# Second edge product of the GINE layers: 64-row matmul pairs into two PSUM banks, with the bias preset and message multiply re-laid to match

A Trainium2 kernel in raw Bass, reviewed for correctness before it was run.

## The reference

~~~python
import numpy as np
import jax
import jax.numpy as jnp
def _softmax(x, axis=-1):
    return jax.nn.softmax(x, axis=axis)
def _gelu(x):
    return jax.nn.gelu(x, approximate=True)
def _silu(x):
    return jax.nn.silu(x)
def _sigmoid(x):
    return jax.nn.sigmoid(x)
def _layernorm(x, axis=-1, eps=1e-05):
    m = jnp.mean(x, axis=axis, keepdims=True)
    v = jnp.var(x, axis=axis, keepdims=True)
    return (x - m) / jnp.sqrt(v + eps)
def _scatter_add(tgt, idx, src, axis=0):
    return tgt.at[idx].add(src)
def _segment_sum(src, seg, n):
    return jax.ops.segment_sum(src, seg, n)
kernel_name = 'mk_gnn_preln_d2_gnn_r32_a006a5'
def setup_inputs(seed: int=0):
    np.random.seed(seed)
    _w = jnp.asarray
    def _rec_inputs():
        import jax
        import jax.numpy as jnp
        _gk = jax.random.key(seed)
        x = -0.000202 + 1 * jax.random.normal(jax.random.fold_in(_gk, 1), (3125, 64), jnp.float32)
        _s = jax.random.randint(jax.random.fold_in(_gk, 2), (50000,), 0, 3125, jnp.int32)
        _d = jax.random.randint(jax.random.fold_in(_gk, 3), (50000,), 0, 3125, jnp.int32)
        _loop = jnp.arange(3125, dtype=jnp.int32)
        src = jnp.concatenate([_s, _d, _loop])
        dst = jnp.concatenate([_d, _s, _loop])
        _o = jnp.argsort(dst, stable=True)
        src = src[_o]
        dst = dst[_o]
        edge_attr_32 = 0.000196303 + 1.00016 * jax.random.normal(jax.random.fold_in(_gk, 11), (103125, 32), jnp.float32)
        return (x, src, dst, edge_attr_32)
    x, src, dst, edge_attr_32 = _rec_inputs()
    def _L0_gnn_setup():
        import jax, jax.numpy as jnp
        import numpy as np
        N = 3125
        E = 25000
        F_IN = 64
        F_OUT = 64
        H = 4
        HOPS = 2
        NEG_SLOPE = 0.2
        def _segment_softmax(scores, dst, num_segments):
            m = jax.ops.segment_max(scores, dst, num_segments=num_segments)
            m = jnp.where(jnp.isneginf(m), 0.0, m)
            ex = jnp.exp(scores - m[dst])
            den = jax.ops.segment_sum(ex, dst, num_segments=num_segments)
            return ex / jnp.maximum(den[dst], 1e-16)
        def _multi_head_attention(x, src, dst, W_att, a_src, a_dst):
            h = jnp.einsum('ni,hio->nho', x, W_att)
            e = jnp.einsum('eho,ho->eh', h[src], a_src) + jnp.einsum('eho,ho->eh', h[dst], a_dst)
            e = jax.nn.leaky_relu(e, NEG_SLOPE)
            alpha = _segment_softmax(e, dst, N)
            msg = alpha[:, :, None] * h[src]
            out = jax.ops.segment_sum(msg, dst, num_segments=N)
            return out.mean(axis=1)
        def _gf(x, src, dst, num_hops):
            ones = jnp.ones((src.shape[0],), x.dtype)
            deg = jax.ops.segment_sum(ones, dst, num_segments=N)
            deg = jnp.maximum(deg, 1.0)[:, None]
            h = x
            for _ in range(num_hops):
                h = jax.ops.segment_sum(h[src], dst, num_segments=N) / deg
            return h
        key = jax.random.key(seed)
        ks = jax.random.split(key, 9)
        node_features = jax.random.normal(ks[0], (N, F_IN), jnp.float32)
        edge_index = jax.random.randint(ks[1], (2, E), 0, N, dtype=jnp.int64)
        s_in = 1.0 / np.sqrt(F_IN)
        s_out = 1.0 / np.sqrt(F_OUT)
        W_att = jax.random.normal(ks[2], (H, F_IN, F_OUT), jnp.float32) * s_in
        a_src = jax.random.normal(ks[3], (H, F_OUT), jnp.float32) * s_out
        a_dst = jax.random.normal(ks[4], (H, F_OUT), jnp.float32) * s_out
        W_g = jax.random.normal(ks[5], (F_IN, F_OUT), jnp.float32) * s_in
        b_g = jnp.zeros((F_OUT,), jnp.float32)
        W_w = jax.random.normal(ks[6], (2 * F_OUT, F_OUT), jnp.float32) * (1.0 / np.sqrt(2 * F_OUT))
        b_w = jnp.zeros((F_OUT,), jnp.float32)
        return {'node_features': node_features, 'edge_index': edge_index, 'W_att': W_att, 'a_src': a_src, 'a_dst': a_dst, 'W_g': W_g, 'b_g': b_g, 'W_w': W_w, 'b_w': b_w}
    _L0_gnn_all = _L0_gnn_setup()
    _L0_gnn_in = {k: v for k, v in _L0_gnn_all.items() if k in ('W_att', 'a_src', 'a_dst', 'W_g', 'b_g', 'W_w', 'b_w')}
    del _L0_gnn_all
    def _L1_gnn_setup():
        import jax, jax.numpy as jnp
        import numpy as np
        N, D, E, ED, L = (3125, 64, 25000, 32, 5)
        LN_EPS = 1e-05
        def _leaky(x):
            return jax.nn.leaky_relu(x, negative_slope=0.1)
        key = jax.random.key(seed)
        ks = jax.random.split(key, 16)
        s = 0.05
        return {'x': jax.random.normal(ks[0], (N, D), dtype=jnp.float32), 'edge_index': jax.random.randint(ks[1], (2, E), 0, N, dtype=jnp.int64), 'edge_attr': jax.random.normal(ks[2], (E, ED), dtype=jnp.float32), 'W1': jax.random.normal(ks[3], (L, D, 2 * D), dtype=jnp.float32) * s, 'b1': jnp.zeros((L, 2 * D), dtype=jnp.float32), 'W2': jax.random.normal(ks[4], (L, 2 * D, D), dtype=jnp.float32) * s, 'b2': jnp.zeros((L, D), dtype=jnp.float32), 'We1': jax.random.normal(ks[5], (L, ED, D), dtype=jnp.float32) * s, 'be1': jnp.zeros((L, D), dtype=jnp.float32), 'We2': jax.random.normal(ks[6], (L, D, D), dtype=jnp.float32) * s, 'be2': jnp.zeros((L, D), dtype=jnp.float32), 'res_w': jnp.ones((L,), dtype=jnp.float32), 'dot_scale': jnp.ones((L,), dtype=jnp.float32), 'ln_g': jnp.ones((L, D), dtype=jnp.float32), 'ln_b': jnp.zeros((L, D), dtype=jnp.float32)}
    _L1_gnn_all = _L1_gnn_setup()
    _L1_gnn_in = {k: v for k, v in _L1_gnn_all.items() if k in ('W1', 'b1', 'W2', 'b2', 'We1', 'be1', 'We2', 'be2', 'res_w', 'dot_scale', 'ln_g', 'ln_b')}
    del _L1_gnn_all
    return {'x': x, 'src': src, 'dst': dst, 'edge_attr_32': edge_attr_32, 'L0_gnn_W_att': _L0_gnn_in['W_att'], 'L0_gnn_a_src': _L0_gnn_in['a_src'], 'L0_gnn_a_dst': _L0_gnn_in['a_dst'], 'L0_gnn_W_g': _L0_gnn_in['W_g'], 'L0_gnn_b_g': _L0_gnn_in['b_g'], 'L0_gnn_W_w': _L0_gnn_in['W_w'], 'L0_gnn_b_w': _L0_gnn_in['b_w'], 'L1_gnn_W1': _L1_gnn_in['W1'], 'L1_gnn_b1': _L1_gnn_in['b1'], 'L1_gnn_W2': _L1_gnn_in['W2'], 'L1_gnn_b2': _L1_gnn_in['b2'], 'L1_gnn_We1': _L1_gnn_in['We1'], 'L1_gnn_be1': _L1_gnn_in['be1'], 'L1_gnn_We2': _L1_gnn_in['We2'], 'L1_gnn_be2': _L1_gnn_in['be2'], 'L1_gnn_res_w': _L1_gnn_in['res_w'], 'L1_gnn_dot_scale': _L1_gnn_in['dot_scale'], 'L1_gnn_ln_g': _L1_gnn_in['ln_g'], 'L1_gnn_ln_b': _L1_gnn_in['ln_b']}
def reference(x, src, dst, edge_attr_32, L0_gnn_W_att, L0_gnn_a_src, L0_gnn_a_dst, L0_gnn_W_g, L0_gnn_b_g, L0_gnn_W_w, L0_gnn_b_w, L1_gnn_W1, L1_gnn_b1, L1_gnn_W2, L1_gnn_b2, L1_gnn_We1, L1_gnn_be1, L1_gnn_We2, L1_gnn_be2, L1_gnn_res_w, L1_gnn_dot_scale, L1_gnn_ln_g, L1_gnn_ln_b):
    import jax
    import jax.numpy as jnp
    def _L0_gnn_ref(node_features, edge_index, W_att, a_src, a_dst, W_g, b_g, W_w, b_w):
        import jax, jax.numpy as jnp
        import numpy as np
        N = 3125
        E = 25000
        F_IN = 64
        F_OUT = 64
        H = 4
        HOPS = 2
        NEG_SLOPE = 0.2
        def _segment_softmax(scores, dst, num_segments):
            m = jax.ops.segment_max(scores, dst, num_segments=num_segments)
            m = jnp.where(jnp.isneginf(m), 0.0, m)
            ex = jnp.exp(scores - m[dst])
            den = jax.ops.segment_sum(ex, dst, num_segments=num_segments)
            return ex / jnp.maximum(den[dst], 1e-16)
        def _multi_head_attention(x, src, dst, W_att, a_src, a_dst):
            h = jnp.einsum('ni,hio->nho', x, W_att)
            e = jnp.einsum('eho,ho->eh', h[src], a_src) + jnp.einsum('eho,ho->eh', h[dst], a_dst)
            e = jax.nn.leaky_relu(e, NEG_SLOPE)
            alpha = _segment_softmax(e, dst, N)
            msg = alpha[:, :, None] * h[src]
            out = jax.ops.segment_sum(msg, dst, num_segments=N)
            return out.mean(axis=1)
        def _gf(x, src, dst, num_hops):
            ones = jnp.ones((src.shape[0],), x.dtype)
            deg = jax.ops.segment_sum(ones, dst, num_segments=N)
            deg = jnp.maximum(deg, 1.0)[:, None]
            h = x
            for _ in range(num_hops):
                h = jax.ops.segment_sum(h[src], dst, num_segments=N) / deg
            return h
        src, dst = (edge_index[0], edge_index[1])
        local = _multi_head_attention(node_features, src, dst, W_att, a_src, a_dst)
        glob = _gf(node_features, src, dst, HOPS)
        glob = glob @ W_g + b_g
        cat = jnp.concatenate([local, glob], axis=-1)
        return cat @ W_w + b_w
    def _L1_gnn_ref(x, edge_index, edge_attr, W1, b1, W2, b2, We1, be1, We2, be2, res_w, dot_scale, ln_g, ln_b):
        import jax, jax.numpy as jnp
        import numpy as np
        N, D, E, ED, L = (3125, 64, 25000, 32, 5)
        LN_EPS = 1e-05
        def _leaky(x):
            return jax.nn.leaky_relu(x, negative_slope=0.1)
        src, dst = (edge_index[0], edge_index[1])
        n = x.shape[0]
        for l in range(W1.shape[0]):
            h = _leaky(x @ W1[l] + b1[l]) @ W2[l] + b2[l]
            e = _leaky(edge_attr @ We1[l] + be1[l]) @ We2[l] + be2[l]
            msg = h[src] * e * dot_scale[l]
            agg = jax.ops.segment_sum(msg, dst, num_segments=n)
            out = x + agg * res_w[l]
            mu = jnp.mean(out, axis=-1, keepdims=True)
            var = jnp.mean(jnp.square(out - mu), axis=-1, keepdims=True)
            x = (out - mu) * jax.lax.rsqrt(var + LN_EPS) * ln_g[l] + ln_b[l]
        return x
    edge_index = jnp.stack([src, dst])
    h = jnp.maximum(_layernorm(x, axis=-1), 0.0)
    x = x + _L0_gnn_ref(h, edge_index, L0_gnn_W_att, L0_gnn_a_src, L0_gnn_a_dst, L0_gnn_W_g, L0_gnn_b_g, L0_gnn_W_w, L0_gnn_b_w)
    h = jnp.maximum(_layernorm(x, axis=-1), 0.0)
    x = x + _L1_gnn_ref(h, edge_index, edge_attr_32, L1_gnn_W1, L1_gnn_b1, L1_gnn_W2, L1_gnn_b2, L1_gnn_We1, L1_gnn_be1, L1_gnn_We2, L1_gnn_be2, L1_gnn_res_w, L1_gnn_dot_scale, L1_gnn_ln_g, L1_gnn_ln_b)
    return x
_drawn_inputs = setup_inputs
def setup_inputs(seed=0):
    import zlib
    import numpy as np
    out = dict(_drawn_inputs(seed))
    spreads = {'L0_gnn_b_g': (0.0, 0.1),
     'L0_gnn_b_w': (0.0, 0.1),
     'L1_gnn_b1': (0.0, 0.1),
     'L1_gnn_b2': (0.0, 0.1),
     'L1_gnn_be1': (0.0, 0.1),
     'L1_gnn_be2': (0.0, 0.1),
     'L1_gnn_res_w': (1.0, 0.2),
     'L1_gnn_dot_scale': (1.0, 0.2),
     'L1_gnn_ln_g': (1.0, 0.2),
     'L1_gnn_ln_b': (0.0, 0.1)}
    factors = {'L0_gnn_a_src': 2.911, 'L0_gnn_a_dst': 8.0}
    for name, (base, spread) in spreads.items():
        noise = np.random.default_rng([zlib.crc32(name.encode()), seed]).standard_normal(out[name].shape)
        drawn = base * np.exp(spread * noise) if base else spread * noise
        out[name] = jnp.asarray(drawn.astype(out[name].dtype))
    for name, factor in factors.items():
        out[name] = (out[name] * factor).astype(out[name].dtype)
    return out
~~~

## The kernel before

This version gave wrong values:

~~~text
output 0 (3125, 64): relative error 3.755e-02 (under 2e-2 is asked for); farthest at (982, 62): 3.7593560218811035 for 1.449925422668457
~~~

Parts that the change does not touch are left out, as marked.

~~~python
from contextlib import ExitStack
import numpy as np
import concourse.bass as bass
from concourse import mybir
from concourse.alu_op_type import AluOpType as ALU
ACT = mybir.ActivationFunctionType
AX = mybir.AxisListType
F32 = mybir.dt.float32
BF16 = mybir.dt.bfloat16
F16 = mybir.dt.float16
I32 = mybir.dt.int32
P = 128
N, F, E, ED = 3125, 64, 103125, 32
H, L = 4, 5
F2 = 2 * F
K = 8
SL = 4
T = -(-E // (P * K)) * K
EP = P * T
CH = T // K
LOOPS = CH // SL - 1
FULL = LOOPS * SL
LAST = E - (P - 1) * T
ON_ACT = 4
KPE = (2, 3)
KMAX = max(KPE)
WIDE = sum(KPE) * P
PE_COLS = CH * KMAX
PIECES = 4
NJ = 25
NJA = 20
HOT = 2 * NJA * WIDE // 2
PAIRS = (5 * CH + 1) // 2
LH = 1
# ... lines 35 to 38 left out
NQ = N // NJ
GJ = 5
NG = NJ // GJ
W1R = F + H
W2R = 2 * F + 1
WH = F + 1
WG = F + H * WH
BIG = 1.0e38
MID = N // 2
NEG = 0.2
LEAK = 0.1
EPS = 1e-5
# ... lines 51 to 53 left out
CN = C_B1 + 1
CE = P
CW = CN + CE
# ... lines 57 to 68 left out
def build(nc, x, src, dst, attr, W_att, a_src, a_dst, W_g, b_g, W_w, b_w, W1, b1, W2, b2, We1, be1, We2, be2,
          res_w, dot_scale, ln_g, ln_b, out):
    ctx = ExitStack()
    with ctx:
        def sb(name, shape, dt=F32):
            return ctx.enter_context(nc.sbuf_tensor(name, shape, dt))
        def sem(name):
            return ctx.enter_context(nc.semaphore(name))
        def dram(name, shape, dt=F32):
            return nc.dram_tensor(name, shape, dt, kind="Internal").ap()
# ... lines 79 to 238 left out
        psum = ctx.enter_context(nc.psum_tensor("psum", [P, 8, 512], F32))
# ... lines 240 to 272 left out
            "xT_ps", "xT_sb", "y_ps", "y_sb", "h_ps", "h_sb", "table_out"))
        gg_ready = [sem(f"gg_ready{s}") for s in range(SL)]
        act_ready = [sem(f"act_ready{s}") for s in range(SL)]
        at_ps, at_sb, ya_ps, ya_sb, e_ready, edge_steps = (sem(n) for n in (
            "at_ps", "at_sb", "ya_ps", "ya_sb", "e_ready", "edge_steps"))
        e1_zero, e1_in, bc_used = sem("e1_zero"), sem("e1_in"), sem("bc_used")
        be_leak_set, ya_z = sem("be_leak_set"), sem("ya_z")
        hot1_done, found1_ps, sum1_done, parts1_ready, left_steps = (sem(n) for n in (
            "hot1_done", "found1_ps", "sum1_done", "parts1_ready", "left_steps"))
        away_set, hot1_act = sem("away_set"), sem("hot1_act")
        src1_in = [sem(f"src1_in{b}") for b in range(2)]
        rowsg_out = [sem(f"rowsg_out{s}") for s in range(SL)]
        nat_in = [sem(f"nat_in{b}") for b in range(2)]
        act_out = [[sem(f"act_out{a}{b}") for b in range(2)] for a in ("_hop", "_gat")]
        mask_set, rows_ready = sem("mask_set"), sem("rows_ready")
        src_cols_set, src_T_ps, src_T_sb, pe_src_out = (sem(n) for n in (
            "src_cols_set", "src_T_ps", "src_T_sb", "pe_src_out"))
        src_in = [sem(f"src_in{b}") for b in range(2)]
        found_ps, hot_done, parts_ready, node_id_set = (sem(n) for n in (
            "found_ps", "hot_done", "parts_ready", "node_id_set"))
        cg_ready, cg_used = sem("cg_ready"), sem("cg_used")
        early_set = sem("early_set")
        be_set = sem("be_set")
        out_ready, out_done = sem("out_ready"), sem("out_done")
        def chunk_rows(rows, c, width):
            return rows[0:EP, :].rearrange("(p t) w -> p t w", p=P)[:, bass.ds(c * K, K), 0:width]
        def uses(s, n=SL):
            return len(range(s, CH, n))
        def node_rows(table):
            return table.rearrange("(q j) w -> q j w", j=NJ)
        def hot_at(pair, j):
            b = pair % 2
            return hot_a[:, b, j, :] if j < NJA else hot_b[b][:, j - NJA, :]
        def msgg(n):
            return psum[:, n % 2, :].rearrange("p (f k) -> p f k", k=K)
        def found(n):
            b = n % 2
            return psum[:, 4 + b:6 + b, :].rearrange("p b n -> p (b n)").rearrange("p (m n) -> p m n", n=2 * P)[:, 0:KPE[b], 0:3 * F]
        def found1(c):
            return psum[:, 3 + 3 * (c % 2), 0:K1 * 3 * W1R].rearrange("p (m n) -> p m n", n=3 * W1R)
        def halves(g):
            return (g + 1) * LH if g < CH else CH * LH + (g - CH + 1) * (L - LH)
        def ya(n):
            if n < CH * LH:
                return psum[:, n % 3, :].rearrange("p (u n) -> p u n", u=2)
            i = (n - CH * LH) % (L - LH)
            return psum[:, i % 2 * 2:i % 2 * 2 + 2, i // 2 * 2 * P:(i // 2 + 1) * 2 * P]
        def in_halves(v):
            return v.rearrange("p (u n) -> p u n", u=2)
        def nth(g, i):
            return halves(g - 1) + i
        def pass_of(g):
            return (0, g, attr_nat, attr_c, act_ring1[:, g % 2], e1_hop, 0, LH) if g < CH else \
                (1, g - CH, attr2_nat, attr2_c, act_ring2[:, (g - CH) % 2], e1_gat, LH, L - LH)
        def tail_at(g):
            return psum[0:NQ, (4, 5, 6, 1, 4)[g], 0:GJ * F]
        def sum_done(n):
            return 5 * n + 1
        def msg_done(n):
            return 5 * n + 2
        def carry_done(n):
            return 5 * n + 3
        def run_done(n):
            return 5 * n + 5
        def grp(g):
            return slice(g * GJ, (g + 1) * GJ)
        block = ctx.enter_context(nc.Block())
        @block.sync
        def _(sp):
# ... lines 342 to 357 left out
            sp.wait_ge(consts_set, 2)
            half = ed_edges[0:EP, :].rearrange("(p a t) h -> p a (t h)", p=P, a=2)
            for a in range(2):
                sp.dma_start(half[:, a, :], zeros[:, :]).then_inc(ed_zeroed, 16)
            for rows, width in ((rows1, F), (rows2, WG), (rowsg, F)):
                sp.dma_start(rows[EP:EP + 1, :], zeros[0:1, 0:width]).then_inc(ed_zeroed, 16)
# ... lines 364 to 403 left out
            def load_cols1(pair):
# ... lines 405 to 408 left out
                for d in range(2):
                    at = (2 * pair + d) % CH * KMAX
                    of = pe_src[at + KMAX - K1:at + KMAX, :].rearrange("m e -> (m e)")
                    sp.dma_start(src_row1[:, pair % 2, d * K1 * P:(d + 1) * K1 * P], of.partition_broadcast(NQ))\
# ... lines 413 to 472 left out
            def load_edges(l, c):
                n = l * CH + c
                s = n % SL
                if n >= SL:
                    sp.wait_ge(e_ready, n - SL + 1)
                sp.dma_start(act_in[:, s, :], acts[l, c, :, :]).then_inc(act_ready[s], 16)
                if n % 2 == 0:
                    if n >= SL:
# ... lines 481 to 515 left out
        def _(pool):
# ... lines 517 to 539 left out
            pool.iota(node_id[:, :], [[1, NJ]], base=-MID, channel_multiplier=NJ,
                      allow_small_or_imprecise_dtypes=True).then_inc(node_id_set, 1)
            pool.iota(q_row[:, :], [[NJ, NQ]], base=0, channel_multiplier=0,
                      allow_small_or_imprecise_dtypes=True).then_inc(consts_set, 1)
            pool.iota(j_row[:, :], [[1, NJ]], base=0, channel_multiplier=0,
                      allow_small_or_imprecise_dtypes=True).then_inc(consts_set, 1)
            pool.iota(dst16[:, T:T + 1], [[0, 1]], base=0, channel_multiplier=1,
                      allow_small_or_imprecise_dtypes=True).then_inc(consts_set, 1)
            pool.iota(bound[:, :], [[T, P]], base=T, channel_multiplier=0,
                      allow_small_or_imprecise_dtypes=True).then_inc(consts_set, 1)
            pool.iota(spare[:, :], [[1, NJ]], base=EP, channel_multiplier=NJ,
                      allow_small_or_imprecise_dtypes=True).then_inc(consts_set, 1)
            pool.memset(ones[:, :], 1.0).then_inc(consts_set, 1)
            pool.memset(t2[:, :, 2 * F:], 1.0).then_inc(consts_set, 1)
# ... lines 554 to 606 left out
            for l in range(L):
                pool.wait_ge(table_out, (l + 1) * (NG * 16))
                settle()
                for c in range(CH):
                    n = l * CH + c
                    if n >= SL:
                        pool.wait_ge(edge_steps, msg_done(n - SL))
                        settle()
                    gather_chunk(c, n % SL, tableh, gatherg, gg_ready, K - KPE[n % 2])
# ... lines 616 to 620 left out
        def _(act):
# ... lines 622 to 634 left out
            def copy_scores(g):
                act.wait_ge(es_ps, g + 1)
                scores = psum[0:NQ, 1, 64:64 + GJ * 2 * H].rearrange("q (k h) -> q k h", k=GJ)
                copy(t1[:, grp(g), F:F + H], scores[:, :, 0:H]).then_inc(es_sb, 1)
                copy(ed_sb[:, grp(g), :], scores[:, :, H:2 * H]).then_inc(es_sb, 1)
            ln_root(0)
            act.wait_ge(v_ps, 1)
            copy(wattT[:, :, :], psum[0:F, 0, 0:H * F].rearrange("p (h i) -> p h i", h=H)).then_inc(v_sb, 1)
            ln_root(1)
            act.wait_ge(v_ps, 2)
            copy(vvec[:, :], psum[0:F, 1, 0:2 * H]).then_inc(v_sb, 1)
            copy_h0(0)
            ln_root(2)
# ... lines 648 to 656 left out
            copy(src_T[:, 0:2, :], psum[:, 6, 0:2 * P].rearrange("p (i e) -> p i e", i=2))
            copy(src_T[0:PE_COLS - 2 * P, 2, :], psum[0:PE_COLS - 2 * P, 6, 2 * P:3 * P]).then_inc(src_T_sb, 1)
            copy_h0(4)
            copy_scores(3)
            copy_scores(4)
            copy(t2[:, :, F:2 * F], t1[:, :, 0:F]).then_inc(t2h_ready, 1)
            act.wait_ge(consts_set, N_CONSTS)
            def copy_attr(g):
                _, _, _, to, _, _, _, _ = pass_of(g)
                act.wait_ge(at_ps, g + 1)
                if g >= 2:
                    act.wait_ge(ya_ps, halves(g - 2))
                    settle()
                copy(to[:, g % 2, :], psum[:, 4 + g % 2, 0:2 * P]).then_inc(at_sb, 1)
            def leaked(g):
                a, c, _, _, ring, _, l0, layers = pass_of(g)
# ... lines 673 to 686 left out
            def one_hot1_act(c):
                pair, half = (c + 3) // 2, 1 - c % 2
                if c == 0 or pair >= (CH + 1) // 2:
                    return
# ... lines 691 to 694 left out
                some = A1 // 2
                at = (c - 1) * 2 * some
                for d in range(some):
                    j = N1 + half * some + d
                    if c > 1:
                        act.wait_ge(away_set, at - some + d + 1)
                    nc.scalar.activation(away[:, d, :], src_row1[:, b, :], ACT.Abs, bias=minus_id[:, j:j + 1]).then_inc(away_set, 1)
                for d in range(some):
                    j = N1 + half * some + d
                    act.wait_ge(away_set, at + d + 1)
                    nc.scalar.activation(hot1[b * NJ + j], away[:, d, :], ACT.Relu, scale=-1.0, bias=ones[0:NQ, 0:1])                        .then_inc(away_set, 1)
                if half:
                    act.wait_ge(away_set, at + 2 * some)
                    act.sem_inc(hot1_act, 1)
            copy_attr(0)
            for c in range(CH):
# ... lines 711 to 716 left out
                settle()
                copy(es_w[:, c * K:(c + 1) * K, :], gather1[:, c % SL, :, F:F + H]).then_inc(es_done, 1)
            for j in range(NJ):
                act.wait_ge(cross_T, j + 1)
                copy(cross[:, j, :], psum[:, 2 + j % 2, 0:NQ]).then_inc(cross_sb, 1)
            copy_attr(CH)
            act.wait_ge(fold_ps, 1)
            copy(wgT[:, :], psum[0:F, 6, 0:F]).then_inc(fold_sb, 1)
            act.wait_ge(fold_ps, 2)
            nc.scalar.mul(fold[:, 0:2, :], psum[:, 7, 0:2 * F].rearrange("p (c f) -> p c f", c=2), 1.0 / H).then_inc(fold_sb, 1)
            copy(fold[0:F, 2, :], psum[0:F, 7, 2 * F:3 * F]).then_inc(fold_sb, 1)
            copy(fold_b[:, :], psum[0:1, 7, 3 * F:4 * F]).then_inc(fold_sb, 1)
            act.wait_ge(w_arg, 1)
            nc.scalar.activation(es_w[:, :, :], es_w[:, :, :], ACT.Exp).then_inc(w_ready, 1)
            def messages(c, s, n):
# ... lines 732 to 734 left out
                for k in range(ON_ACT):
                    for h in range(H):
                        weight = es_w[:, bass.ds(c * K + k, 1), h]
                        nc.scalar.activation(msg2[:, s % 2, k, F + h * WH:F + (h + 1) * WH], gather2[:, s, k, F:W2R],
                                             ACT.Copy, scale=weight)
                copy(msg2[:, s % 2, :, 0:F], gather2[:, s, :, 0:F]).then_inc(hopcopy, 1)
                if c + 2 < CH:
                    copy_attr(CH + c + 2)
# ... lines 743 to 752 left out
            for j in range(NJ):
                act.wait_ge(aT_ps, j + 1)
                copy(aT[:, j % 2, 0:2, :], psum[:, 5 + j % 2, 0:2 * P].rearrange("p (c q) -> p c q", c=2)[:, :, 0:NQ])
                copy(aT[0:F, j % 2, 2, :], psum[0:F, 5 + j % 2, 2 * P:2 * P + NQ]).then_inc(aT_sb, 1)
                if j >= GJ and j % GJ == 3:
                    act.wait_ge(ln_var, NG + j // GJ)
                    ln_sqrt(j // GJ - 1).then_inc(ln_std, 1)
            def node_weights(l):
                copy(cur_n[:, :], pack[:, bass.ds(l, 1), 0:CN].rearrange("p a c -> p (a c)")).then_inc(cur_n_ready, 1)
            def edge_weights(l):
                copy(cur[:, :], pack[:, bass.ds(l, 1), CN:].rearrange("p a c -> p (a c)")).then_inc(cur_ready, 1)
            def copy_xT(l, g):
                act.wait_ge(xT_ps, l * NG + (g + 1))
                copy(xT[:, 0:2, :], psum[:, 0, 0:2 * P].rearrange("p (m n) -> p m n", n=P)[:, :, 0:NQ])
                copy(xT[0:F, 2, :], psum[0:F, 0, 2 * P:2 * P + NQ]).then_inc(xT_sb, 1)
            def biased(l, g):
                act.wait_ge(y_ps, l * NG + (g + 1))
                b = g % 2 if l == 0 else 0
                for u in range(2):
                    of = psum[:, 2 + 3 * b + u, 0:(3 - u) * P].rearrange("p (m n) -> p m n", n=P)[:, :, 0:NQ]
                    ins = nc.scalar.activation(z2[b][:, u::2, :], of, ACT.Identity, bias=cur_n[:, C_B1:C_B1 + 1])
                ins.then_inc(z_sb, 1)
            def edge_acts(l):
                def spread_mask(c):
                    n = l * CH + c
                    if n >= 2:
                        act.wait_ge(edge_steps, run_done(n - 2))
                    of = mask[:, c * K + 1:(c + 1) * K].unsqueeze(1).to_broadcast([P, F, K - 1])
                    copy(mask_x[:, n % 2, :, 1:K], of).then_inc(mask_set, 1)
                def preset(c):
                    n = l * CH + c
                    if n >= 2:
                        act.wait_ge(edge_steps, msg_done(n - 2))
                    copy(psum[:, 2 + n % 2, :].rearrange("p (k f) -> p k f", f=F),
                         be_all[:, l:l + 1, :].to_broadcast([P, K, F])).then_inc(be_set, 1)
                def by_rows(c):
                    n = l * CH + c
                    s = n % SL
                    act.wait_ge(edge_steps, run_done(n))
                    if n >= SL:
                        act.wait_ge(rowsg_out[s], 16 * (n // SL))
                        settle()
                    copy(run1[:, s, :, :], run_t[:, n % 2, :, :].rearrange("p f k -> p k f")).then_inc(rows_ready, 1)
                act.wait_ge(z_sb, (l + 1) * NG)
                preset(0)
                preset(1)
                spread_mask(0)
                for c in range(CH):
                    if c + 1 < CH:
                        spread_mask(c + 1)
                    if c + 2 < CH:
                        preset(c + 2)
                    by_rows(c)
            def node_acts(l, more):
                if more:
                    act.wait_ge(e_ready, l * CH + CH)
                    settle()
                    edge_weights(l + 1)
                for g in range(NG):
                    act.wait_ge(ln_var, l * NG + (2 * NG + g + 1))
                    ln_sqrt(g).then_inc(ln_std, 1)
                    if more:
                        copy_xT(l + 1, g)
                        biased(l + 1, g)
                if more:
                    act.wait_ge(h_ps, l * NG + 2 * NG)
                    settle()
            act.wait_ge(pack_in, N_PACK * 16)
# ... lines 821 to 832 left out
            for l in range(L - 1):
                node_weights(l + 1)
                edge_acts(l)
                node_acts(l, True)
            edge_acts(L - 1)
            node_acts(L - 1, False)
        @block.tensor
        def _(pe):
            mm = nc.tensor.matmul
            def settle():
                pe.sem_inc(passed[1], 1)
# ... lines 844 to 849 left out
            for a in range(2):
                for h in range(H):
                    ins = mm(psum[0:F, 1, a * H + h:a * H + h + 1], wattT[:, h, :], avec[:, a, h:h + 1],
                             start=True, stop=True)
            ins.then_inc(v_ps, 1)
            def transpose_group(x_tile, bank, signal):
# ... lines 856 to 862 left out
            for g in range(NG):
# ... lines 864 to 875 left out
                for k in range(GJ):
                    ins = mm(psum[0:NQ, 1, 64 + k * 2 * H:64 + (k + 1) * 2 * H], hT2[g % 2][:, k, :], vvec[:, :],
                             start=True, stop=True)
                ins.then_inc(es_ps, 1)
            pe.wait_ge(diag_ready, 1)
            for a in range(2):
                ins = mm(psum[:, 0, a * P:(a + 1) * P], ones[:, :], diag[:, a, :], start=True, stop=True)
            ins.then_inc(bc_ready, 1)
            def rows_of(i):
                j, a = i // 2, i % 2
                pe.wait_ge(row_hot_set, j + 1)
                if i:
                    pe.wait_ge(counted, i)
                mm(psum[0:NQ, 7, 0:T0 + a], row_hot[:, j % 2, :], dst16[:, a * T0:(a + 1) * T0 + a], start=True, stop=True)\
                    .then_inc(count_ps, 1)
            def transpose_attr(g):
# ... lines 892 to 942 left out
            for c in range(CH):
# ... lines 944 to 950 left out
                elif c == 2 * NJ + 1:
                    pe.wait_ge(incl_ready, 1)
                    mm(psum[0:NQ, 7, 0:1], shift[0:NQ, 0:NQ], incl[:, NJ - 1:NJ], start=True, stop=True).then_inc(before_ps, 1)
            pe.wait_ge(at_sb, CH)
            pe.wait_ge(ya_sb, CH * LH)
# ... lines 956 to 970 left out
            for a in range(2):
                pe.wait_ge(diag4_ready, a + 1)
                mm(psum[:, a, :], ones[:, :], diag4[:, :, :].rearrange("p h n -> p (h n)"),
                   start=True, stop=True).then_inc(bc4_ready, 1)
            pe.wait_ge(cross_sb, NJ)
            pe.wait_ge(hop_steps, CH * K)
# ... lines 977 to 988 left out
            pe.wait_ge(fold_sb, 1)
            mm(psum[0:F, 7, 2 * F:3 * F], wgT[:, :], ww_sb[:, 1, :], start=True, stop=True).then_inc(fold_ps, 1)
            pe.wait_ge(w_arg, 1)
            for c in range(CH):
# ... lines 993 to 999 left out
            pe.wait_ge(fold_sb, 4)
            mm(psum[0:NQ, 7, 0:F], ones[0:1, 0:NQ], fold_b[0:1, :], start=True, stop=True).then_inc(fold_ps, 1)
            tail2 = run2[:, (CH - 1) % 2, K - 1, :]
            def tails2(g):
                if g:
                    pe.wait_ge(c2_used, g)
                for k in range(GJ):
                    ins = mm(psum[0:NQ, k, 0:WG], cross[:, g * GJ + k, :], tail2, start=True, stop=True)
                ins.then_inc(c2_ready, 1)
            tails2(0)
            for i in range(NJ + 1):
# ... lines 1011 to 1022 left out
                if i:
# ... lines 1024 to 1031 left out
                    for c in range(3):
                        w = P if c < 2 else F
                        ins = mm(o, aT[0:w, j % 2, c, :], fold[0:w, c, :], start=(c == 0), stop=(c == 2))
                    if k == GJ - 1:
                        ins.then_inc(x1_ps, 1)
# ... lines 1037 to 1044 left out
            def first_product(l, g, banks):
                pe.wait_ge(xT_sb, l * NG + (g + 1))
                settle()
                for k in range(GJ):
                    half = slice(k % 2 * F, k % 2 * F + F)
                    ins = mm(psum[:, banks + k % 2, k // 2 * P:k // 2 * P + NQ], cur_n[half, C_W1:C_W1 + F2], xT[half, k // 2, :],
                             start=True, stop=True)
                ins.then_inc(y_ps, 1)
            def second_product(l, g, of):
# ... lines 1054 to 1057 left out
                for k in range(GJ):
                    ins = mm(psum[0:NQ, 7, k * F:(k + 1) * F], of[:, k, :], cur_n[:, C_W2:C_W2 + F], start=True, stop=True)
                ins.then_inc(h_ps, 1)
            def node_mlp_first():
# ... lines 1062 to 1069 left out
                        transpose_x(0, g + 1)
                    if g:
                        second_product(0, g - 1, yp2[(g - 1) % 2])
            def node_mlp(l, tail):
                pe.wait_ge(cur_n_ready, l + 1)
                settle()
                for g in range(NG):
                    transpose_x(l, g)
                    first_product(l, g, 2)
                    if g == 0:
                        tails_group(NG - 1, tail, cg_ready, cg_used, (l - 1) * NG)
                    second_product(l, g, yp)
            def edge_products(l):
                def look_up(c):
                    n = l * CH + c
                    b = n % 2
                    pe.wait_ge(hot_done, n // 2 + 1)
                    if n >= 2:
                        pe.wait_ge(edge_steps, sum_done(n - 2))
                    settle()
                    for m in range(KPE[b]):
                        at = (b * KPE[0] + m) * P
                        for j in range(NJ):
                            ins = mm(found(n)[:, m, :], hot_at(n // 2, j)[:, at:at + P],
                                     parts[:, j, :, :].rearrange("q a f -> q (a f)"), start=(j == 0), stop=(j == NJ - 1))
                    ins.then_inc(found_ps, 1)
                def second_half(c):
                    n = l * CH + c
                    b = n % 2
                    pe.wait_ge(act_ready[n % SL], 16 * (n // SL + 1))
                    pe.wait_ge(be_set, n + 1)
                    settle()
                    for u in range(4):
                        o = psum[:, 2 + b, u * P:(u + 1) * P]
                        at = ((u % 2) * 2 + u // 2) * P
                        ins = mm(o, act_in[:, n % SL, at:at + P], cur[:, :], start=False, stop=(u == 3), skip_group_check=True)
                    ins.then_inc(e_ready, 1)
                pe.wait_ge(cur_ready, l + 1)
                pe.wait_ge(parts_ready, l + 1)
                settle()
                for c in range(CH):
                    second_half(c)
                    look_up(c)
                pe.wait_ge(rows_ready, (l + 1) * CH)
                pe.wait_ge(edge_steps, run_done(l * CH + CH - 1))
                settle()
            def tail_g(l):
                return run1[:, (l * CH + CH - 1) % SL, K - 1, :]
            node_mlp_first()
            for l in range(L - 1):
                edge_products(l)
                for g in range(NG - 1):
                    tails_group(g, tail_g(l), cg_ready, cg_used, l * NG)
                node_mlp(l + 1, tail_g(l))
            edge_products(L - 1)
            tails(tail_g(L - 1), cg_ready, cg_used, (L - 1) * NG)
        @block.vector
        def _(dve):
            tt = nc.vector.tensor_tensor
            ts = nc.vector.tensor_scalar
            stt = nc.vector.scalar_tensor_tensor
            st = Steps(dve, dve_steps)
            def per_node(v, g, width=F):
                return v[:, grp(g)].unsqueeze(2).to_broadcast([NQ, GJ, width])
            def centred(xs, g):
                return stt(cen[:, g % 2, :, :], xs, float(F), st_sum[:, g % 2, :].unsqueeze(2).to_broadcast([NQ, GJ, F]),
                           ALU.mult, ALU.subtract)
            def square_sum(st, n, g):
                st.wait(n)
                st.then(tt(sq[:, :, :], cen[:, g % 2, :, :], cen[:, g % 2, :, :], ALU.mult))
                nc.vector.tensor_reduce(st_var[:, g % 2, :], sq[:, :, :], AX.X, ALU.add).then_inc(ln_var, 1)
            def norm_relu(st, xs, g, to, n_std, signal):
# ... lines 1142 to 1151 left out
                if back:
                    st.wait(m)
                    stt(to[:, grp(g - 1), 0:F], cen[:, b, :, :], 0.0, st_std[:, b, :].unsqueeze(2).to_broadcast([NQ, GJ, F]),
                        ALU.max, ALU.mult).then_inc(signal, 1)
                if front:
# ... lines 1157 to 1314 left out
            for a, state in ((0, highest[:, T - 1, :]), (1, from_right[:, 0, :])):
                if a:
                    dve.wait_ge(bc4_ready, a)
                tt(diag4[:, :, :], ident[:, :].unsqueeze(1).to_broadcast([P, H, P]),
                   state.unsqueeze(2).to_broadcast([P, H, P]), ALU.mult).then_inc(diag4_ready, 1)
            st.then(tt(highest, highest, from_right, ALU.max))
            for a in range(2):
                dve.wait_ge(bc4_ready, a + 1)
                tt(reached, psum[:, a, :].rearrange("p (h n) -> p h n", h=H),
                   pen_m[:, a, :].unsqueeze(1).to_broadcast([P, H, P]), ALU.add).then_inc(bc4_used, 1)
                dve.wait_ge(bc4_used, a + 1)
                st.then(nc.vector.tensor_reduce(carry[:, a, :], reached, AX.X, ALU.max))
# ... lines 1327 to 1352 left out
            def weigh(c, s, k):
                return tt(msg2[:, s % 2, k, F:WG].rearrange("p (h w) -> p h w", h=H),
                          gather2[:, s, k, F:W2R].unsqueeze(1).to_broadcast([P, H, WH]),
                          es_w[:, bass.ds(c * K + k, 1), :].rearrange("p a h -> p (a h)").unsqueeze(2)
                          .to_broadcast([P, H, WH]), ALU.mult)
            ON_DVE = K - ON_ACT
            def gat_chunk(c, s, n1):
# ... lines 1360 to 1387 left out
            def gat_nodes(g):
# ... lines 1389 to 1398 left out
                for k in range(GJ):
                    st.done(tt(c2[:, k, 0:H * F].rearrange("q (h f) -> q h f", h=H), heads[:, k, :, 0:F],
                               recd[:, k, :].unsqueeze(2).to_broadcast([NQ, H, F]), ALU.mult))
                tt(c2[:, :, H * F:], agg2[:, grp(g), 0:F], per_node(cmean, g), ALU.mult).then_inc(cat2_ready, 1)
            def residual(g):
# ... lines 1404 to 1407 left out
            dve.wait_ge(fold_ps, 3)
            tt(xin[:, :, :], xin[:, :, :], psum[0:NQ, 7, 0:F].unsqueeze(1).to_broadcast([NQ, NJ, F]), ALU.add).then_inc(fold_sb, 1)
            dve.wait_ge(fold_sb, 5)
            for g in range(NG + 1):
# ... lines 1412 to 1424 left out
                    ins.then_inc(hot_done, 1)
            def split_h(st, l):
                dve.wait_ge(h_sb, l * NG + NG)
                st.then(nc.vector.tensor_copy(parts[:, :, 0, :], hsb[:, :, :]))
                st.then(tt(agg[:, :, :], hsb[:, :, :], parts[:, :, 0, :], ALU.subtract))
                st.then(nc.vector.tensor_copy(parts[:, :, 1, :], agg[:, :, :]))
                tt(parts[:, :, 2, :], agg[:, :, :], parts[:, :, 1, :], ALU.subtract).then_inc(parts_ready, 1)
            def leaky(l, g):
                dve.wait_ge(z_sb, l * NG + (g + 1))
                b = g % 2 if l == 0 else 0
                stt(yp2[b], z2[b], LEAK, z2[b], ALU.mult, ALU.max).then_inc(y_sb, 1)
            def add_b2(l, g):
                dve.wait_ge(h_ps, l * NG + (g + 1))
                tt(hsb[:, grp(g), :], psum[0:NQ, 7, 0:GJ * F].rearrange("q (k f) -> q k f", f=F),
                   b2_rows[:, bass.ds(l, 1), :].to_broadcast([NQ, GJ, F]), ALU.add).then_inc(h_sb, 1)
            def edge_sums(l, gs):
                gs.then(nc.vector.tensor_copy(cur_ln[:, :], lnp[:, bass.ds(l, 1), :].rearrange("q a c -> q (a c)")))
                gs.then(tt(cur_ln[:, 2 * F:2 * F + 1], cur_ln[:, 2 * F:2 * F + 1], cur_ln[:, 2 * F + 1:2 * F + 2], ALU.mult))
                dve.sem_inc(passed[3], 1)
                def edge_chunk(c):
                    n = l * CH + c
                    s, b = n % SL, n % 2
                    def piece(i, late=False):
                        at = (1 - b) * PIECES + i
                        if (n + 3) // 2 < PAIRS and late == (c == CH - 1):
                            one_hot((n + 3) // 2, NJ * at // (2 * PIECES), NJ * (at + 1) // (2 * PIECES))
                    dve.wait_ge(found_ps, n + 1)
                    nc.vector.tensor_reduce(gatherg[:, s, K - KPE[b]:, :], found(n).rearrange("p m (a f) -> p m f a", a=3),
                                            AX.X, ALU.add).then_inc(edge_steps, 1)
                    piece(0)
                    dve.wait_ge(edge_steps, sum_done(n))
                    dve.wait_ge(e_ready, n + 1)
                    dve.wait_ge(gg_ready[s], 16 * (K - KPE[b]) * (n // SL + 1))
                    tt(msgg(n).rearrange("p f k -> p k f"), psum[:, 2 + b, :].rearrange("p (k f) -> p k f", f=F),
                       gatherg[:, s, :, :], ALU.mult).then_inc(edge_steps, 1)
                    piece(1)
                    dve.wait_ge(edge_steps, msg_done(n))
                    first = msgg(n)[:, :, 0]
                    if c:
                        stt(first, run_t[:, 1 - b, :, K - 1], mask[:, c * K:c * K + 1], first, ALU.mult, ALU.add)\
                            .then_inc(edge_steps, 1)
                    else:
                        dve.sem_inc(edge_steps, 1)
                    piece(2)
                    dve.wait_ge(edge_steps, carry_done(n))
                    dve.wait_ge(mask_set, n + 1)
                    if n >= 2:
                        dve.wait_ge(rows_ready, n - 1)
                    for f in (0, F // 2):
                        half = slice(f, f + F // 2)
                        nc.vector.tensor_tensor_scan(run_t[:, b, half, :].rearrange("p f k -> p (f k)"),
                                                     mask_x[:, b, half, :].rearrange("p f k -> p (f k)"),
                                                     msgg(n)[:, half, :].rearrange("p f k -> p (f k)"), 0.0, ALU.mult, ALU.add)\
                            .then_inc(edge_steps, 1)
                    piece(3)
                    dve.wait_ge(edge_steps, run_done(n))
                    return piece
                for c in range(CH):
                    piece = edge_chunk(c)
                for i in range(PIECES):
                    piece(i, late=True)
            def node_norm(l, gs, more):
                for g in range(NG):
                    b = g % 2
                    a = agg[:, grp(g), :]
                    dve.wait_ge(agg_in[g], l * (GJ * 16) + 3 * GJ * 16)
                    dve.wait_ge(cg_ready, l * NG + (g + 1))
                    tt(a, a, tail_at(g).rearrange("q (k f) -> q k f", f=F), ALU.add).then_inc(cg_used, 1)
# ... lines 1493 to 1502 left out
                    gs.then(tt(cen[:, b, :, :], cen[:, b, :, :],
                               st_std[:, b, :].unsqueeze(2).to_broadcast([NQ, GJ, F]), ALU.mult))
                    gs.then(tt(cen[:, b, :, :], cen[:, b, :, :],
                               cur_ln[:, 0:F].unsqueeze(1).to_broadcast([NQ, GJ, F]), ALU.mult))
                    tt(xg[:, grp(g), :], cen[:, b, :, :], cur_ln[:, F:2 * F].unsqueeze(1).to_broadcast([NQ, GJ, F]),
                       ALU.add).then_inc(x_ready, 1)
                if more:
# ... lines 1510 to 1524 left out
            for l in range(L - 1):
                gs = Steps(dve, prep_steps, l * N_GINE_STEPS)
                edge_sums(l, gs)
                node_norm(l, gs, True)
                split_h(gs, l + 1)
                assert gs.n == N_GINE_STEPS, gs.n
            gs = Steps(dve, prep_steps, (L - 1) * N_GINE_STEPS)
            edge_sums(L - 1, gs)
            node_norm(L - 1, gs, False)
            dve.wait_ge(x_ready, (L + 1) * NG)
            tt(xin[:, :, :], x1[:, :, :], xg[:, :, :], ALU.add).then_inc(out_ready, 1)
    return nc
N_WEIGHTS = 3 + 1 + 1 + 4
N_PACK = 4 + 2 + 1
N_CONSTS = 20
N_GINE_STEPS = 2 + NG * (4 + 3) + 3
def kernel(x, src, dst, edge_attr_32, **weights):
    import concourse.bacc as bacc
    from concourse.bass_utils import run_bass_kernel_spmd
    nc = bacc.Bacc("TRN2", target_bir_lowering=False, num_devices=1)
    names = ("W_att", "a_src", "a_dst", "W_g", "b_g", "W_w", "b_w")
    ordered = [x, src, dst, edge_attr_32] + [weights["L0_gnn_" + n] for n in names]
# ... lines 1547 to 1549 left out
    for i, a in enumerate(ordered):
        a = np.ascontiguousarray(a)
        arrays[f"in_{i}_dram"] = a
        args.append(nc.dram_tensor(f"in_{i}_dram", a.shape, mybir.dt.from_np(a.dtype), kind="ExternalInput").ap())
    out = nc.dram_tensor("out_dram", (N, F), F32, kind="ExternalOutput").ap()
# ... lines 1555 to 1557 left out
~~~

## The change

The second edge matmul used a 128-row contraction against a block-diagonal `cur`, half of which is zeros. The change issues each product as two 64-row matmuls on the diagonal blocks `cur[half, half]`, so that the two row tiles of the PE array can work side by side. Row tile q writes bank 2+q. Each chunk therefore takes half the columns of both banks through the new view `e_tile(n)`. The ACT bias preset and the DVE message multiply use the same view, and the semaphore protocol is unchanged.

~~~diff
--- before.py
+++ after.py
@@ -302,8 +302,10 @@
             return table.rearrange("(q j) w -> q j w", j=NJ)
         def hot_at(pair, j):
             b = pair % 2
             return hot_a[:, b, j, :] if j < NJA else hot_b[b][:, j - NJA, :]
+        def e_tile(n):
+            return psum[:, 2:4, n % 2 * 4 * F:(n % 2 + 1) * 4 * F].rearrange("p q (u f) -> p u q f", f=F)
         def msgg(n):
             return psum[:, n % 2, :].rearrange("p (f k) -> p f k", k=K)
         def found(n):
             b = n % 2
@@ -782,10 +784,10 @@
                 def preset(c):
                     n = l * CH + c
                     if n >= 2:
                         act.wait_ge(edge_steps, msg_done(n - 2))
-                    copy(psum[:, 2 + n % 2, :].rearrange("p (k f) -> p k f", f=F),
-                         be_all[:, l:l + 1, :].to_broadcast([P, K, F])).then_inc(be_set, 1)
+                    copy(e_tile(n),
+                         be_all[:, l:l + 1, :].unsqueeze(1).to_broadcast([P, 4, 2, F])).then_inc(be_set, 1)
                 def by_rows(c):
                     n = l * CH + c
                     s = n % SL
                     act.wait_ge(edge_steps, run_done(n))
@@ -1099,11 +1101,13 @@
                     pe.wait_ge(act_ready[n % SL], 16 * (n // SL + 1))
                     pe.wait_ge(be_set, n + 1)
                     settle()
                     for u in range(4):
-                        o = psum[:, 2 + b, u * P:(u + 1) * P]
                         at = ((u % 2) * 2 + u // 2) * P
-                        ins = mm(o, act_in[:, n % SL, at:at + P], cur[:, :], start=False, stop=(u == 3), skip_group_check=True)
+                        for q in range(2):
+                            half = slice(q * F, (q + 1) * F)
+                            ins = mm(e_tile(n)[:, u, q, :], act_in[half, n % SL, at:at + P], cur[half, half],
+                                     start=False, stop=True, skip_group_check=True)
                     ins.then_inc(e_ready, 1)
                 pe.wait_ge(cur_ready, l + 1)
                 pe.wait_ge(parts_ready, l + 1)
                 settle()
@@ -1454,10 +1458,10 @@
                     piece(0)
                     dve.wait_ge(edge_steps, sum_done(n))
                     dve.wait_ge(e_ready, n + 1)
                     dve.wait_ge(gg_ready[s], 16 * (K - KPE[b]) * (n // SL + 1))
-                    tt(msgg(n).rearrange("p f k -> p k f"), psum[:, 2 + b, :].rearrange("p (k f) -> p k f", f=F),
-                       gatherg[:, s, :, :], ALU.mult).then_inc(edge_steps, 1)
+                    tt(msgg(n).rearrange("p f (u q) -> p u q f", q=2), e_tile(n),
+                       gatherg[:, s, :, :].rearrange("p (u q) f -> p u q f", q=2), ALU.mult).then_inc(edge_steps, 1)
                     piece(1)
                     dve.wait_ge(edge_steps, msg_done(n))
                     first = msgg(n)[:, :, 0]
                     if c:
~~~

## The check

The check is the build for the chip, then a run in the instruction-level simulator with its race detector on. The run must end, and the outputs must be finite and agree with the reference within bounds. The ways it can end:

A. it passes
B. a data race: two accesses to the same memory (SBUF, PSUM or DRAM) that nothing orders, a PSUM bank conflict among them
C. a semaphore race: a wait that different increments can meet, or an increment or clear that is not ordered with a wait and can change what the wait sees
D. deadlock or hang: instructions wait on each other for ever, whether the build finds the cycle, the simulator stops, or the run times out
E. NaN or inf turns up in an output or on the way
F. wrong values: finite, but they differ from the reference by more than the check allows
G. a read of memory that was never written or still holds another tile's data, or an access out of bounds
H. the build refuses the kernel: no space, an operand or instruction that the hardware rules do not allow, or a check of the builder such as low-precision accumulation
I. the chip stops the program with an error

## The review, before the run

**Indices and layout.** The old output column u·128 + q·64 + f meant k = 2u+q. `e_tile(n)[:, u, q, :]` is bank 2+q, column (n%2)·256 + u·64. The multiply splits k as `(u q)` for both `msgg` and `gatherg`, so the order of k agrees. Taking `cur[half, half]` equals the old product if `cur` is block-diagonal. Safe.

**Build.** Operands starting at partition 64 are already used by `first_product`. The multiply has three free dimensions and only one PSUM input (`e_tile`). `found(n)` at odd n already makes DVE read two banks in one instruction. The broadcast from [P,1,1,F] to [P,4,2,F] matches. Safe.

**Counts.** `be_set` gains one per preset and PE waits for n+1. `e_ready` gains one on the last matmul (u=3, q=1), and PE completes matmuls in order. `edge_steps` still gains five per chunk. `act_in` is reloaded only after `e_ready`. Safe.

**Reuse of the same columns.** `preset(n+2)` waits for `msg_done(n)`, and the matmul waits for `be_set`. At the end of a layer PE waits for `run_done` of the last chunk before `first_product` rewrites banks 2 and 3. ACT waits for all of `z_sb` before presetting. Byte ranges are ordered.

**Same bank, other columns.** Even and odd chunks formerly had a bank each; now both live in banks 2 and 3. `preset(n+2)` on ACT is ordered after `msg(n)`, but not against `second_half(n+1)` on PE or the DVE read of chunk n+1. PE's `second_half(n+2)` is likewise unordered with DVE's `msg(n+1)`. On the chip this is a bank collision. If the detector works per bank, the failure is B. The second-pass `ya` also places two slots in the column halves of one bank pair, and the earlier version ran through to the comparison. That suggests byte granularity, but the `ya` waits are not shown.

**Written-bits: the least trusted place.** The bias is written by ACT, and every edge matmul has `start=False`, so the bias survives only where the written-bit is set. The Trainium skill's PSUM page says ACT writes never change the bits. It also says a first-in-group matmul clears the bits of its whole 2 KiB bank over the quadrants it writes, then sets only its own columns.

The last such matmuls in banks 2 and 3 before each edge loop are those of `first_product`, with `start=True`, on all 128 partitions:
- Bank 2 gets k=0, 2, 4, and the last leaves only columns 256–380 set.
- Bank 3 gets k=1, 3, and the last leaves only columns 128–252 set.

Nothing between there and `second_half` sets the rest. Transposes use bank 0, `second_product` uses bank 7, and tails use banks 4, 5, 6 and 1.

In the new layout the first two chunks of each layer behave as follows:
- Even n (columns 0–255): only bank 3, u=2,3 keeps its bias, so k=5 and 7. Six of eight edges lose `be2`.
- Odd n (columns 256–511): only bank 2, u=0,1 keeps it, so k=0 and 2. Six of eight lose it.

In the kept blocks, the last three features of the second 64-column block are lost too. From the third chunk on all bits are set and the bias is added.

So 12 of the first 16 edges of every partition miss `be2`, in all five layers. The old layout also lost 12 of 16: k=0–3, 6, 7 in bank 2 and all but k=2, 3 in bank 3.

A node has about 33 edges, so one or two nodes near each of 128 partition starts are badly wrong. `be2` has spread 0.1, about the size of the product itself. This fits the earlier relative error of 3.755e-02. The worst node, 982, also fits: partition 40 starts at edge 40·808 = 32320, near node 979. The change moves which k are hit without reducing the number, so the error should stay near 3–4e-2 against a bound of 2e-2.

A cure would be to have all bits set in banks 2 and 3 before the first preset, or to put the bias through the PE with `start=True`, or to add it after the product.

**NaN, unwritten reads.** The preset covers all 512 columns, and an overwrite yields finite values. Safe.

Chances: A 6%, B 20%, C 1%, D 1%, E 1%, F 66%, G 1%, H 3%, I 1%.
Forecast: F.

## The result

The version failed with a data race.

~~~text
PsumBankConflict: PSUM bank conflict (core 0): PE WRITE(psum) and the earlier Activation WRITE(psum) both use PSUM bank 2, partitions 0-31, and nothing orders them: the earlier instruction is Activation instruction #3446 and engine PE is only synchronized with Activation instructions through #3445. Two engines may not access one 2048-byte PSUM bank within the same 32-partition quadrant at the same time, reads included and whether or not their bytes overlap (here partitions 0-127 on Activation and 0-127 on PE): the bank is one single-ported RAM per partition and the hardware does not arbitrate. On trn2 the NEFF runs to completion and NRT reports TRAINIUM_NC_ERROR_TYPE_PSUM_COLLISION (NRT_EXEC_COMPLETED_WITH_ERR, code 1004), a colliding read can return corrupted data and a colliding Activation or DVE write is mostly dropped; measured for every pairing of a PE write, an Activation read or write and a DVE read or write in one block, clean across quadrants and across banks. Order the two with a semaphore wait, or put them on different banks. (neuron-cc's scheduler fences such pairs, in a pass concourse does not run; Tile serializes the accesses to each PSUM bank.)
Prior Instruction I-27860 : ACT TensorCopy out=[dt.float32@psum_set+1280:[[4096, 128], [64, 4], [512, 2], [1, 64]]] in=[dt.float32@diag4_set:[[512, 128], [0, 4], [0, 2], [1, 64]]]  update:S[be_set]++1
Current Instruction I-41245 :  PE Matmult out=[dt.float32@psum_set+1024:[[4096, 128], [1, 64]]] in=[dt.float32@arena_set+16291:[[18468, 64], [1, 64]], dt.float32@arena_set+12800:[[18468, 64], [1, 128]]] start_tensor_calc=False stop_tensor_calc=True tile_size=(64, 128) tile_position=(0, 0) 
~~~

## The repair

A later version passed the same check. Against the failing version:

~~~diff
--- before.py
+++ after.py
@@ -287,32 +287,33 @@
         mask_set, rows_ready = sem("mask_set"), sem("rows_ready")
         src_cols_set, src_T_ps, src_T_sb, pe_src_out = (sem(n) for n in (
             "src_cols_set", "src_T_ps", "src_T_sb", "pe_src_out"))
         src_in = [sem(f"src_in{b}") for b in range(2)]
         found_ps, hot_done, parts_ready, node_id_set = (sem(n) for n in (
             "found_ps", "hot_done", "parts_ready", "node_id_set"))
         cg_ready, cg_used = sem("cg_ready"), sem("cg_used")
         early_set = sem("early_set")
         be_set = sem("be_set")
+        e_open = sem("e_open")
         out_ready, out_done = sem("out_ready"), sem("out_done")
         def chunk_rows(rows, c, width):
             return rows[0:EP, :].rearrange("(p t) w -> p t w", p=P)[:, bass.ds(c * K, K), 0:width]
         def uses(s, n=SL):
             return len(range(s, CH, n))
         def node_rows(table):
             return table.rearrange("(q j) w -> q j w", j=NJ)
         def hot_at(pair, j):
             b = pair % 2
             return hot_a[:, b, j, :] if j < NJA else hot_b[b][:, j - NJA, :]
         def e_tile(n):
-            return psum[:, 2:4, n % 2 * 4 * F:(n % 2 + 1) * 4 * F].rearrange("p q (u f) -> p u q f", f=F)
+            return (psum[:, 1:3, 0:4 * F], psum[:, 3:8:4, 0:4 * F])[n % 2].rearrange("p q (u f) -> p u q f", f=F)
         def msgg(n):
-            return psum[:, n % 2, :].rearrange("p (f k) -> p f k", k=K)
+            return psum[:, 0, :].rearrange("p (f k) -> p f k", k=K)
         def found(n):
             b = n % 2
             return psum[:, 4 + b:6 + b, :].rearrange("p b n -> p (b n)").rearrange("p (m n) -> p m n", n=2 * P)[:, 0:KPE[b], 0:3 * F]
         def found1(c):
             return psum[:, 3 + 3 * (c % 2), 0:K1 * 3 * W1R].rearrange("p (m n) -> p m n", n=3 * W1R)
         def halves(g):
             return (g + 1) * LH if g < CH else CH * LH + (g - CH + 1) * (L - LH)
         def ya(n):
             if n < CH * LH:
@@ -789,19 +790,19 @@
                          be_all[:, l:l + 1, :].unsqueeze(1).to_broadcast([P, 4, 2, F])).then_inc(be_set, 1)
                 def by_rows(c):
                     n = l * CH + c
                     s = n % SL
                     act.wait_ge(edge_steps, run_done(n))
                     if n >= SL:
                         act.wait_ge(rowsg_out[s], 16 * (n // SL))
                         settle()
                     copy(run1[:, s, :, :], run_t[:, n % 2, :, :].rearrange("p f k -> p k f")).then_inc(rows_ready, 1)
-                act.wait_ge(z_sb, (l + 1) * NG)
+                act.wait_ge(e_open, l + 1)
                 preset(0)
                 preset(1)
                 spread_mask(0)
                 for c in range(CH):
                     if c + 1 < CH:
                         spread_mask(c + 1)
                     if c + 2 < CH:
                         preset(c + 2)
                     by_rows(c)
@@ -1103,18 +1104,24 @@
                     settle()
                     for u in range(4):
                         at = ((u % 2) * 2 + u // 2) * P
                         for q in range(2):
                             half = slice(q * F, (q + 1) * F)
                             ins = mm(e_tile(n)[:, u, q, :], act_in[half, n % SL, at:at + P], cur[half, half],
                                      start=False, stop=True, skip_group_check=True)
                     ins.then_inc(e_ready, 1)
                 pe.wait_ge(cur_ready, l + 1)
+                pe.wait_ge(z_sb, (l + 1) * NG)
+                pe.wait_ge(h_sb, (l + 1) * NG)
+                for bank in (1, 2, 3, 7):
+                    ins = mm(psum[:, bank, :], ident[:, 0:P // 2].bitcast(BF16), cross_flat[:, 0:2 * P].bitcast(BF16),
+                             start=True, stop=True)
+                ins.then_inc(e_open, 1)
                 pe.wait_ge(parts_ready, l + 1)
                 settle()
                 for c in range(CH):
                     second_half(c)
                     look_up(c)
                 pe.wait_ge(rows_ready, (l + 1) * CH)
                 pe.wait_ge(edge_steps, run_done(l * CH + CH - 1))
                 settle()
             def tail_g(l):
~~~

## Which parts matter

Each of these was run through the same check:

- only the part of the repair at lines 296 to 296 (from `out_ready, out_done = sem("out_ready"), sem("out_done")`) of the failing version: failed with a data race, as before
- only the part of the repair at lines 307 to 309 (from `return psum[:, 2:4, n % 2 * 4 * F:(n % 2 + 1) * 4 * F].rearrange("p q `) of the failing version: failed with a data race ("PsumBankConflict: PSUM bank conflict (core 0): Activation WRITE(psum) and the earlier DVE READ(psum) both use PSUM bank 7, partitions 0-31, and nothing orders them: the earlier instruction is DVE instruction #3863 and engine Activation is only synchronized with DVE instructions through #3862. Two engines may not access one 2048-byte PSUM bank within the same 32-partition quadrant at the same time, reads included and whether or not their bytes overlap (here partitions 0-124 on DVE and 0-127 on Activation): the bank is one single-ported RAM per partition a")
- the repair without its part at lines 307 to 309 (from `return psum[:, 2:4, n % 2 * 4 * F:(n % 2 + 1) * 4 * F].rearrange("p q `) of the failing version: failed with a data race, as before
- the repair without its part at lines 798 to 798 (from `act.wait_ge(z_sb, (l + 1) * NG)`) of the failing version: failed with a data race ("PsumBankConflict: PSUM bank conflict (core 0): Activation WRITE(psum) and the earlier DVE READ(psum) both use PSUM bank 7, partitions 0-31, and nothing orders them: the earlier instruction is DVE instruction #3863 and engine Activation is only synchronized with DVE instructions through #3862. Two engines may not access one 2048-byte PSUM bank within the same 32-partition quadrant at the same time, reads included and whether or not their bytes overlap (here partitions 0-124 on DVE and 0-127 on Activation): the bank is one single-ported RAM per partition a")
- the repair without its part at lines 1112 to 1112 (from `pe.wait_ge(parts_ready, l + 1)`) of the failing version: deadlocked ("DeadlockException: Deadlock detected! / simulate(): machine quiescent with 21 timeline(s) still parked — deadlock: /   core 0 I-10563: parked on SemWait { wait: SyncWait { sync_type: semaphore, id: 211, ant_name: Some("edge_steps"), wait_mode: sem_ge_imm, wait_value: Some(2), wait_reg: None }, receive_overhead_ns: 8 }")

## Why

**The fault.** `e_tile(n)` is `psum[:, 2:4, n % 2 * 4 * F:(n % 2 + 1) * 4 * F]`. Even chunks take columns 0–255 of banks 2 and 3, and odd chunks take columns 256–511 of the same two banks. Before the change, chunk n had bank 2 + n % 2 to itself.

The waits stayed as they were for that older layout. PE enters `second_half` after `pe.wait_ge(be_set, n + 1)`, which covers `preset(n)` but not `preset(n+1)`. ACT issues `preset(0)` and `preset(1)` back to back, because `if n >= 2` skips the wait for both in layer 0.

**The message.** ACT's output starts at `psum_set+1280` = 1024 + 256: bank 2, column 256, so an odd chunk. PE's output starts at `psum_set+1024`: bank 2, column 0, with `tile_position=(0, 0)`, so u = 0, q = 0 of an even chunk.

PE is synchronized through ACT #3445, and the conflicting write is #3446, the very next ACT instruction. Only `preset(0)` followed by `preset(1)` stand next to each other like this. Any later pair of presets in a layer has at least one `spread_mask` between them. The source of the copy has no offset, which fits l = 0. The pair is therefore `preset(1)` against the first matmul of `second_half(0)` in layer 0. The bytes are disjoint, but the bank and quadrants are the same.

By the code, three further pairs are open in later trips: `second_half(n+1)` against DVE's read in the message multiply of chunk n, and `preset(n+2)` against both PE's and DVE's work on chunk n+1. The run stopped before reaching them.

**What removes it.** Lines 307–309 give even chunks banks 1 and 2 and odd chunks banks 3 and 7. Within one parity the old waits form a complete chain:
- the preset waits for `msg_done(n - 2)`;
- PE waits for `be_set`;
- DVE waits for `e_ready`.

The two row tiles still write different banks. Bank 1 becomes free because `msgg` shrinks to bank 0. In the lines printed, DVE alone writes and reads that bank within the edge loop, and it waits for `run_done(n)` before the next chunk.

The repair without these lines fails as before, so this repair needs them. Alone they are not sufficient. That run fails on bank 7 between a DVE read of partitions 0–124 and an ACT write. `add_b2` fits, since it reads `psum[0:NQ, 7, 0:GJ * F]`. ACT's `act.wait_ge(z_sb, (l + 1) * NG)` does not cover it.

**The second half of the repair.** Line 798 makes ACT wait for `e_open`. PE raises `e_open` only after `pe.wait_ge(h_sb, (l + 1) * NG)`, which follows every `add_b2` of that layer. Leaving out line 798 gives the same bank 7 message, so this wait is needed too.

Leaving out the inserted block at line 1112 deadlocks. In code order ACT stands at `act.wait_ge(e_open, l + 1)` before `preset(0)`, and nobody raises that semaphore. PE then stands in `second_half(0)` for `be_set`, and DVE stands in its first `edge_chunk` for `found_ps`. The printed park on `edge_steps` ≥ 2, which is `msg_done(0)`, lies downstream of these. The declaration at line 296 only supplies the semaphore, and alone it changes nothing.

This cures the race, because accesses by different engines now fall in different banks or are ordered.

**Not settled.** The four `start=True` matmuls also set the written-bits across banks 1, 2, 3 and 7 before ACT's presets. That fits the earlier 3.755e-02 error, but no run separates the matmuls from the semaphore they carry. An ordering-only repair, with the new banks and a direct ACT wait on `h_sb`, was not run.

## On a chip

Yes, it can do harm. The Trainium skill's PSUM page reports that two engines touching one bank in one quadrant at the same time raise a collision error (status 1004), with disjoint columns included. A colliding ScalarE write is mostly dropped, so part of the bias preset could be lost if the two writes overlap in time, which was not run on a chip.

## The review in hindsight

The review named the cause and chose another letter. Under "Same bank, other columns" it said that both parities now live in banks 2 and 3, and that ACT's preset for one chunk is not ordered against PE's `second_half` of the neighbour. It even wrote "On the chip this is a bank collision."

The wrong step follows: "That suggests byte granularity, but the `ya` waits are not shown." It took an inference from waits that cannot be read as evidence about the detector, and so gave B only 20%. The Trainium skill's PSUM page sets the unit as bank × quadrant whatever the columns, and option B lists a PSUM bank conflict by name. "Byte ranges are ordered" was true, but it answered the wrong question.

The order of failure was missed as well. A conflict in the first chunk of layer 0 stops the run long before any output is compared. So B had to come before F even if the values were also wrong.

Counting the prologue would have shown it: `preset(0)`, `preset(1)`, then `pe.wait_ge(be_set, n + 1)` with n = 0 needs only one increment.

The written-bit argument was not tested by this run. The opening matmuls in the repair fit it, but no run isolates them.

## What to carry to other kernels

When a double buffer moves from one PSUM bank per slot to column halves of shared banks, list again every pair of engines that work on neighbouring slots. Waits that ordered only the same slot no longer suffice, because the unit of conflict is the bank and quadrant, not the bytes. A buffer moved into a bank used by another phase also needs an order against every engine that reads or writes that bank in that phase; bank 7 showed it here with a reader. When two faults are suspected, ask which one the check reaches first.
